# A change to a kernel

A Trainium2 kernel in raw Bass. Each change is traced through the code before it is run; then its result is given, and at the end why.

## The inputs

From the reference program:

~~~python
kernel_name = 'mk_flamingo_gated_d1_seqx_r4_28e059'
~~~

The reference program's inputs, by name, type and shape:

~~~text
x: float32 [16, 256, 512]
ctx_2048: float32 [16, 256, 512]
g_xattn: float32 [1]
g_ffn: float32 [1]
L0_xattn_time_decay: float32 [512]
L0_xattn_time_first: float32 [512]
L0_ffn_router: float32 [512, 8]
L0_ffn_w_up_gate: float32 [8, 512, 704]
L0_ffn_w_down: float32 [8, 352, 512]
L0_ffn_shared_w_up_gate: float32 [512, 2816]
L0_ffn_shared_w_down: float32 [1408, 512]
~~~

## The kernel

This version passes the check below. Parts that the changes do not touch are left out, as marked.

~~~python
from collections import namedtuple
from contextlib import ExitStack
import concourse.bass as bass
from concourse import mybir
F32, F16, U32 = mybir.dt.float32, mybir.dt.float16, mybir.dt.uint32
ALU, ACT, AX = mybir.AluOpType, mybir.ActivationFunctionType, mybir.AxisListType
P = 128
BATCH, STEPS, D = 16, 256, 512
KT = D // P
TILES = BATCH * STEPS // P
UNITS = BATCH
UT = STEPS // P
UN = UT * P
# ... lines 14 to 17 left out
E, TOPK, I, J = 8, 2, 352, 1408
# ... lines 19 to 30 left out
NPOS = NTOK * TOPK // P + E - 1
START = [max(0, NPOS - ET * (E - e)) for e in range(E)]
HOMES = 3
STAGED = 8
LOAD_AHEAD = 4
SECOND = 5
TABLE_AT = 9
SECOND_AT = {2: [0], 3: [1, 2], 4: [3], 5: [4], 6: [5, 6], 7: [7], 8: [8, 9], 9: [10]}
EARLY = 2
EARLY_SLOTS = [(v, m) for v in (12, 13, 14) for m in (0, 5, 7, 10)][:WCH]
EARLY_AT = {slot: q for q, slot in enumerate(EARLY_SLOTS)}
EARLY_LOAD_AT = {((v, m + 1) if m + 1 < JT else (v + 1, 0)): q + 2 for q, (v, m) in enumerate(EARLY_SLOTS) if q + 2 < WCH}
SMALL = 9728
TABS = 6
PSTEPS = 8
PMADE = 10
CMADE = 6 + 6 + 4 + E - 1
HELD = 3
PE_TURNED = 2
SQ = 32
FIRST_HELD = UNITS - HELD
HTILES = HELD * UT
SP_N = 3
LOOP = (1, 6)
FIRST_AT = {
    "stats_x": (-21, -16),
    "norm_k": (-19, -13),
    "turn_k": (-18, -12),
    "exp_k": (-18, -12),
    "factors": (-16, -10),
    "turn_v": (-16, -10),
    "load_v": (-16, -10),
    "den": (-14, -9),
    "num": (-13, -8),
    "divide": (-12, -7),
    "turn_y": (-11, -6),
    "add_y": (-10, -5),
    "norm_x2": (-9, -4),
    "split_x": (-8, -3),
    "logits": (-6, -1),
    "choose": (-6, 1),
# ... lines 72 to 97 stand in the diff
UP_LO_AT = {(-2, 7): [0], (-2, 9): [1], (-1, 2): [2], (-1, 4): [3], (-1, 5): [4], (-1, 9): [5], (-1, 10): [6],
            (0, 0): [7], (0, 2): [8], (0, 4): [9], (0, 5): [10]}
DN_HI_AT = {(0, 5): [0], (0, 6): [1], (0, 7): [2], (0, 9): [3], (0, 10): [4, 5], (1, 0): [6], (1, 1): [7],
            (1, 3): [8], (1, 5): [9], (1, 6): [10]}
DN_LO_AT = {(0, 7): [0], (0, 8): [1], (0, 9): [2], (0, 10): [3], (1, 0): [4, 5], (1, 2): [6, 7], (1, 4): [8],
            (1, 5): [9], (1, 7): [10]}
W_LOAD_AT = {(-2, 6): [4, 5], (-2, 9): [6, 7], (-1, 1): [8], (-1, 2): [9, 10]}
D_LOAD_AT = {(0, 3): range(0, 4), (0, 4): range(4, 8), (0, 5): range(8, JT)}
class Unit(namedtuple("Unit", "n i")):
    @property
    def v(self):
        return 2 * self.n + self.i
    @property
    def par(self):
        return self.i % 2
    @property
    def half(self):
        return self.n + self.i // 2
    @property
    def fixed(self):
        return isinstance(self.n, int)
    def shift(self, d):
        return Unit(self.n, self.i + d)
    def exists(self):
        return not self.fixed or 0 <= self.v < UNITS
    def tile(self, k):
        return UT * self.v + k
class Route(namedtuple("Route", "i base c0 nt at")):
    @property
    def pre(self):
        return self.nt + 2
    @property
    def end(self):
        return self.base + self.pre + 8
def group_route(g):
    return Route(g, 14 * g, GT * g, GT, 0)
LAST = [Route(GROUPS - 1, 14 * (GROUPS - 1), TILES - GT, UT, 0), Route(GROUPS, 14 * (GROUPS - 1) + 12, TILES - UT, UT, UT)]
def turned_by_pe(u):
    return u.fixed and u.v < PE_TURNED
def tiles_at(stage, u, s):
    found = []
    for table, first in ((FIRST_AT, True), (STAGE_AT, False)):
        for k, o in enumerate(table[stage]):
            v = u.shift(-(o // JT))
            if o % JT == s and v.exists() and turned_by_pe(v) == first:
                found.append((v, k))
    return found
def key(u, s):
    return (u.v, s) if u.fixed else None
def build(nc, x, ctx_in, g_x, g_f, t_decay, t_first, router, w_ug, w_dn, s_ug, s_dn, out):
    es = ExitStack()
    with es:
        def sb(name, shape, dt):
            return es.enter_context(nc.sbuf_tensor(name, shape, dt))
        def pb(name, shape):
            return es.enter_context(nc.psum_tensor(name, shape, F32))
        def sem(name):
            return es.enter_context(nc.semaphore(name))
        xhl_d = nc.dram_tensor("xhl_d", (NTOK, 2 * D), F16, kind="Internal").ap()
        moe_d = nc.dram_tensor("moe_d", (NTOK + 4 * P, D), F32, kind="Internal").ap()
        k_d = nc.dram_tensor("k_d", (P, D), F32, kind="Internal").ap()
        y_d = nc.dram_tensor("y_d", (P, D), F32, kind="Internal").ap()
        slot_d = nc.dram_tensor("slot_d", (TRASH + TOPK * NTOK, 2), F32, kind="Internal").ap()
        acc = sb("acc", [P, TILES * D], F32)
        wreg = sb("wreg", [P, JT * 3 * 1024], F16)
        HW = JT * 2 * UN
        hreg = sb("hreg", [P, 3 * HW], F16)
        xT = sb("xT", [P, 2, 2, KT, UN], F16)
        srng = sb("srng", [P, 3, UN], F32)
        wkv = sb("wkv", [P, 7700], F32)
        wsp = hreg[:, 2 * HW:2 * HW + 2 * (1024 + 3 * D)].bitcast(F32)
        sU = wreg[:, 0:JT * 2048].rearrange("p (m g h k c) -> p m g h k c", m=JT, g=2, h=2, k=KT)
        sD = wreg[:, JT * 2048:JT * 3072].rearrange("p (j h c) -> p j h c", j=JT, h=2)
        hh = hreg[:, :].rearrange("p (u j h t) -> p u j h t", u=3, j=JT, h=2)
        ust = ([acc[:, (16 + 2 * m) * D:(18 + 2 * m) * D] for m in range(8)] +
               [hreg[:, HW + 2048 * r:HW + 2048 * (r + 1)].bitcast(F32) for r in range(2)] + [wsp[:, 0:1024]])
        ust = [t.rearrange("p (g k c) -> p g k c", g=2, k=KT) for t in ust]
        dst = ([acc[:, (12 + j) * D:(13 + j) * D] for j in range(4)] +
               [acc[:, (8 + j) * D:(9 + j) * D] for j in range(4)] +
               [wsp[:, 1024 + D * j:1024 + D * (j + 1)] for j in range(3)])
        at = [0]
        def carve(words):
            a = wkv[:, at[0]:at[0] + words]
            at[0] += words
            return a
        ctxb = [carve(D) for _ in range(2)]
        kbuf = carve(D)
        ek = carve(D)
        scan_in = carve(2 * KT * SEG).rearrange("p (n k s) -> p n k s", n=2, k=KT)
        scan_out = carve(2 * KT * SEG).rearrange("p (n k s) -> p n k s", n=2, k=KT)
        nd = carve(2 * D).rearrange("p (n k t) -> p n k t", n=2, k=KT)
        y_of_nd = nd[:, 0].rearrange("p k t -> p (k t)")
        decay = carve(KT * SEG).rearrange("p (k s) -> p k s", k=KT)
        xln = [carve(D) for _ in range(2)]
        x16 = [carve(D).bitcast(F16) for _ in range(2)]
        assert at[0] == 7700
        UW = 2 * 2 * KT * I
        EW = UW + IT * 2 * D
        home = acc[:, 0:HOMES * EW // 2].bitcast(F16).rearrange("p (n c) -> p n c", n=HOMES)
        eU = [home[:, n, 0:UW].rearrange("p (g h k c) -> p g h k c", g=2, h=2, k=KT) for n in range(HOMES)]
        eD = [home[:, n, UW:EW].rearrange("p (j h c) -> p j h c", j=IT, h=2) for n in range(HOMES)]
        at[0] = 0
        xg = [xT[:, 0].rearrange("p h k t -> p (h k t)")[:, 2 * D * r:2 * D * (r + 1)] for r in range(2)]
        xg += [carve(D).bitcast(F16) for r in range(2)]
        xgT = carve(4 * KT * P).bitcast(F16).rearrange("p (r h k t) -> p r h k t", r=4, h=2, k=KT)
        ostage = [carve(D) for _ in range(3)]
# ... lines 204 to 219 left out
        assert fr[0] <= FIRST_HELD * UT * D
        wst = [acc[:, 2 * EW // 2 + D * r:2 * EW // 2 + D * (r + 1)] for r in range(2)]
        assert 2 * EW // 2 + 2 * D <= SMALL
# ... lines 223 to 250 left out
        wst += wst + [freed(D) for _ in range(SECOND - 2)]
        assert fr[0] <= HOMES * EW // 2
        sUw = wreg[:, 0:JT * 2048].bitcast(F32)
        wst += [sUw[:, D * r:D * (r + 1)] for r in range(STAGED)]
        sums = sUw[:, STAGED * D:(STAGED + HTILES) * D].rearrange("p (j c) -> p j c", j=HTILES)
# ... lines 256 to 292 left out
        PT = pb("PT", [P, 512])
# ... lines 294 to 299 left out
        x_in = [[sem(f"x_in{p}{k}") for k in range(UT)] for p in range(2)]; v_in = [sem(f"v_in{r}") for r in range(2)]
        bn_done = [sem(f"bn{n}") for n in range(2)]; inv_done = [sem(f"inv{n}") for n in range(2)]
        k_out = sem("k_out"); k_in = sem("k_in"); y_out = sem("y_out"); y_in = sem("y_in")
# ... lines 303 to 306 left out
        rcp_done = sem("rcp_done"); y_done = sem("y_done"); y_turned = sem("y_turned"); x2_done = sem("x2_done")
        xln_ready = sem("xln_ready"); xhi_ready = sem("xhi_ready"); xlo_ready = sem("xlo_ready")
# ... lines 309 to 337 left out
                return []
            return [(n + EARLY, q) for q in range(WCH) if (q // 2 if q < 6 else q - 3) == m]
        ew_in = [sem(f"ew_in{r}") for r in range(2 + SECOND + STAGED)]
        ew_hi = sem("ew_hi"); ew_lo = sem("ew_lo")
        eup_ready = sem("eup_ready"); esilu_done = sem("esilu_done"); eh_ready = sem("eh_ready")
        ehhi_ready = sem("ehhi_ready"); ehlo_ready = sem("ehlo_ready")
        eh_turned = sem("eh_turned"); edown_ready = sem("edown_ready"); ostaged = sem("ostaged")
        rows_added = [sem(f"rows_added{r}") for r in range(2)]; moe_started = sem("moe_started")
        sums_in = sem("sums_in")
        combined = sem("combined"); out_stored = sem("out_stored")
        def acc_tile(c):
            return acc[:, bass.ds(c * D, D)]
        block = es.enter_context(nc.Block())
        x_rows, ctx_rows, out_rows = (t.rearrange("b t d -> (b t) d") for t in (x, ctx_in, out))
        ug_v = s_ug.rearrange("(k p) (g m c) -> p g m k c", p=P, g=2, m=JT)
        dn_v = s_dn.rearrange("(j p) c -> p j c", p=P)
        MOE_PARTS = FIRST_HELD + 1
        EARLY_PARTS = 11
        up_set = [(PU[0], PU[1]), (PU[2], PL)]
        def ring_of(u, m):
            n = JT * u.v + m
            if m >= SP_N:
                return n - SP_N + 1
            if u.fixed and u.v == 0:
                return None
            return JT * (u.v - 1) + max(q for q in range(JT) if q % SP_N == m) + 1
        @block.sync
        def _(sp):
            def wait_alone(s, v):
                sp.wait_ge(s, v)
                sp.sem_inc(sp_waits, 1)
            def load_x(u, k):
                c = u.tile(k)
                sp.dma_start(acc_tile(c), x_rows[bass.ds(c * P, P), :]).then_inc(x_in[u.par][k], 16)
            def load_blocks(buf, rows, landed):
                for q in range(P // SQ):
                    sp.dma_start(buf[q * SQ:(q + 1) * SQ, :].rearrange("p (k b j) -> p k b j", k=KT, j=SQ),
                                 rows.rearrange("(b i) (k q j) -> q i k b j", i=SQ, k=KT, j=SQ)[q]).then_inc(landed, 16)
            def store_k(c):
                wait_alone(k_norm, c + 1)
                sp.dma_start(k_d, kbuf).then_inc(k_out, 16)
            def load_k(c):
                wait_alone(k_out, 16 * (c + 1 - UT * PE_TURNED))
                load_blocks(kbuf, k_d, k_in)
# ... lines 382 to 390 stand in the diff
                else:
                    load_blocks(ctxb[r], ctx_rows[bass.ds(c * P, P), :], v_in[r])
            def load_u(m):
                for g in range(2):
                    sp.dma_start(ust[m][:, g], ug_v[:, g, m]).then_inc(wu_in[m], 16)
            def load_d(j):
                sp.dma_start(dst[j], dn_v[:, j]).then_inc(wd_in[j], 16)
            def turn_and_store(u, k):
                c = u.tile(k)
                wait_alone(xlo_ready, c + 1)
                if not (u.fixed and u.v < 2):
                    wait_alone(up_ready, JT * (u.v - 1))
                sp.dma_start_transpose(
                    xT[:, u.par, :, :, k * P:(k + 1) * P].rearrange("p h k t -> p (h k) t"), x16[k]).then_inc(x_turned[k], 16)
                sp.dma_start(xhl_d[bass.ds(c * P, P), :], x16[k]).then_inc(xhl_stored[k], 16)
            def start_sums(u):
                wait_alone(down_added, UT * u.v + UT)
                sp.dma_start(moe_d[bass.ds(u.v * UN, UN), :].rearrange("(j p) d -> p j d", p=P),
                             acc[:, bass.ds(u.v * UT * D, UT * D)].rearrange("p (j d) -> p j d", j=UT)).then_inc(moe_started, 16)
            def load_chunk(e, q):
                w = WCH * e + q
                r = chunk_home(w)[0]
                if e == 0 and w >= 2:
                    sp.wait_ge(ew_lo, w - 1)
                elif e == 1:
                    sp.wait_ge(ew_lo, max(WCH, w - SECOND + 1))
                elif w >= EARLY * WCH + STAGED:
                    sp.wait_ge(ew_lo, w - STAGED + 1)
                if q < 2 * KT:
                    k, g = q // 2, q % 2
                    sp.dma_start(wst[r][:, 0:I], w_ug[e, k * P:(k + 1) * P, g * I:(g + 1) * I]).then_inc(ew_in[r], 16)
                else:
                    j = q - 2 * KT
                    sp.dma_start(wst[r][0:IM[j], :], w_dn[e, j * P:j * P + IM[j], :]).then_inc(ew_in[r], 16)
            def unit(u, first=0):
# ... lines 426 to 435 stand in the diff
                            load_ctx(v.tile(k) + 2, k)
                    for m in W_LOAD_AT.get(key(u, s), ()):
                        load_u(m)
                    for v, k in tiles_at("split_x", u, s):
                        turn_and_store(v, k)
                        if v.shift(2).exists():
                            if u.fixed and u.v in (1, 2):
                                sp.wait_ge(wd_lo, 5 if u.v == 1 and k == 0 else 6 if u.v == 1 else JT)
                                sp.wait_ge(wu_lo, JT)
# ... lines 445 to 452 stand in the diff
                        load_d(j)
                    if key(u, s) == (0, 7):
                        sp.wait_ge(pmade, PMADE)
                        sp.dma_start(moe_d[NTOK - HTILES * P:NTOK + 4 * P, :].rearrange("(p a) (b c) -> p (a b) c", p=P, c=P),
                                     zeros[:, :].unsqueeze(1).to_broadcast([P, (HTILES + 4) * KT, P])).then_inc(moe_started, 16)
            for k in range(UT):
                load_x(Unit(0, 0), k)
                load_ctx(k, k)
            load_u(0)
            for k in range(UT):
                load_x(Unit(0, 1), k)
            for m in range(1, 4):
                load_u(m)
            unit(Unit(0, -2), 1)
            for v in range(-1, 2):
                unit(Unit(0, v))
            with sp.Fori(*LOOP) as n:
                for i in range(2):
                    unit(Unit(n, i))
            for v in range(2 * LOOP[1], UNITS - 1):
                if v == EARLY_SLOTS[0][0]:
                    sp.wait_ge(moe_started, 16 * EARLY_PARTS)
                    for q in range(2):
                        load_chunk(0, q)
                unit(Unit(0, v))
            def turn_slots(t):
                sp.wait_ge(gathered[t % 4], 16 * (t // 4 + 1))
                if t >= 4:
                    wait_alone(eup_ready, t - 3)
                sp.dma_start_transpose(xgT[:, t % 4].rearrange("p h k t -> p (h k) t"), xg[t % 4]).then_inc(xg_turned[t % 4], 16)
            sp.wait_ge(moe_started, 16 * MOE_PARTS)
            for q in range(WCH):
                load_chunk(1, q)
            for t in range(4):
                turn_slots(t)
            sp.wait_ge(up_ready, JT * UNITS)
            for t in range(LOAD_AHEAD):
                for e, q in chunks_at(t):
                    load_chunk(e, q)
            for t in range(NPOS):
                if t + 4 < NPOS:
# ... lines 494 to 496 left out
            for r in range(2):
                sp.wait_ge(rows_added[r], 16 * ((NPOS + 1 - r) // 2))
            held = FIRST_HELD * UN
            sp.dma_start(sums, moe_d[held:NTOK, :].rearrange("(j p) d -> p j d", p=P)).then_inc(sums_in, 16)
            for lo in range(0, held, held // 2):
                sp.dma_start(out_rows[lo:lo + held // 2, :].rearrange("(p a) d -> p (a d)", p=P),
                             moe_d[lo:lo + held // 2, :].rearrange("(p a) d -> p (a d)", p=P)).then_inc(out_stored, 16)
            for c in range(FIRST_HELD * UT, TILES):
                sp.wait_ge(combined, HTILES)
                sp.wait_ge(down_added, c + 1)
                sp.dma_start(out_rows[c * P:(c + 1) * P, :], acc[:, c * D:(c + 1) * D]).then_inc(out_stored, 16)
            sp.wait_ge(out_stored, 16 * (2 + HTILES))
            sp.wait_ge(moe_started, 16 * MOE_PARTS)
            for r in range(2):
                sp.wait_ge(xhl_stored[r], 16 * UNITS)
            sp.wait_ge(slots_sent, 16 * TOPK * TILES)
        @block.gpsimd
        def _(pool):
# ... lines 515 to 539 left out
            def wait_alone(s, v):
                pool.wait_ge(s, v)
                pool.sem_inc(pool_waits, 1)
# ... lines 543 to 552 left out
            def factors(c):
# ... lines 554 to 591 left out
            def unit(u, first=0):
                for s in range(first, JT):
# ... lines 594 to 597 left out
                    for v, k in tiles_at("factors", u, s):
                        factors(v.tile(k))
                    for v, k in tiles_at("den", u, s):
                        add_den(v.tile(k))
                    for v, k in tiles_at("num", u, s):
                        add_num(v.tile(k))
                    for v, k in tiles_at("add_y", u, s):
# ... lines 605 to 611 left out
                    for v, k in tiles_at("stats_x", u, s):
# ... lines 613 to 668 left out
            for r in LAST:
                for t in range(UT):
# ... lines 671 to 703 left out
        def _(act):
# ... lines 705 to 714 left out
            def wait_alone(s, v):
                act.wait_ge(s, v)
                act.sem_inc(act_waits, 1)
# ... lines 718 to 727 left out
            def norm_k(c):
# ... lines 729 to 732 left out
            def exp_k(c):
# ... lines 734 to 736 left out
                act.activation(ek, PT[:, :], ACT.Exp).then_inc(ek_ready, 1)
            def norm_x2(u, k):
                c = u.tile(k)
                if not (u.fixed and u.v == 0):
                    wait_alone(xlo_ready, c - 1)
# ... lines 742 to 744 left out
                act.activation(xln[k], acc_tile(c), ACT.Identity, bias=nmr[:, 1:2], scale=rstd[:, 1:2]).then_inc(xln_ready, 1)
                act.activation(x16[k][:, 0:D], acc_tile(c), ACT.Identity, bias=nmr[:, 1:2],
# ... lines 747 to 762 left out
            def hidden_hi(u, m, buf):
                n = JT * u.v + m
                r = m % SP_N
                if m == 0:
# ... lines 767 to 770 left out
                    elif buf < 2:
                        act.wait_ge(down_ready, UT * (u.v - 1))
# ... lines 773 to 779 left out
            def unit(u, first=0, also=None):
                for s in range(first, JT):
                    for v, k in tiles_at("norm_x2", u, s):
                        norm_x2(v, k)
                    for v, k in tiles_at("norm_k", u, s):
                        norm_k(v.tile(k))
                    for v, k in tiles_at("exp_k", u, s):
                        exp_k(v.tile(k))
# ... lines 788 to 854 left out
        def _(pe):
# ... lines 856 to 859 left out
            def turn_k(u, k):
# ... lines 861 to 866 left out
                turn(PT, kbuf).then_inc(k_turned, 1)
            def turn_v(u, k):
# ... lines 869 to 875 left out
            def turn_y(u, k):
# ... lines 877 to 879 left out
                turn(PT, y_of_nd).then_inc(y_turned, 1)
            def logits(u, k):
# ... lines 882 to 902 left out
            def up_pair(u, m, attend, attend_late):
                n = JT * u.v + m
                r = m % SP_N
                if m == 0:
                    for k in range(UT):
# ... lines 908 to 922 left out
                                           start=(kt == 0 and a + b == 0), stop=(kt == KT - 1 and a == 1))
                            done += 1
                mm.then_inc(up_ready, 1)
            def turn_table():
                pe.wait_ge(slots_back, 16)
                pe.wait_ge(v_used, TILES)
                pe.wait_ge(psteps, PSTEPS + 2)
                pe.matmul(PR[:, 0:NPOS], tokt[:, :, 0], Pm, start=True, stop=False)
                pe.matmul(PR[:, 0:NPOS], lane, spare, start=False, stop=False)
                pe.matmul(PR[:, 0:NPOS], ones, spare_at, start=False, stop=True).then_inc(slots_turned, 1)
                pe.matmul(PR[:, NPOS:2 * NPOS], tokt[:, :, 1], Pm, start=True, stop=True).then_inc(slots_turned, 1)
            def count_all():
                r = LAST[1]
                pe.wait_ge(rsteps, r.base + r.pre + 2)
                pe.matmul(PL[0:E * ET, 0:E], pref[:, 1, 0:E * ET], ohx[:, 0, :], start=True, stop=True).then_inc(counts_ready, 1)
            def place_homes():
                pe.wait_ge(psteps, PSTEPS)
                pe.matmul(PL[0:1, E:E + NPOS], home_of, Pm, start=True, stop=True).then_inc(homes_turned, 1)
                pe.matmul(PL[0:1, E + NPOS:E + 2 * NPOS], one, Pm, start=True, stop=True).then_inc(homes_turned, 1)
            def down_block(u, j):
                if u.fixed and u.v == 0:
                    pe.wait_ge(wd_lo, j + 1)
                elif j == 0:
                    pe.wait_ge(down_added, UT * u.v)
                pe.wait_ge(hlo_ready, JT * u.v + j + 1)
                for t in range(UT):
                    for a, b in ((0, 0), (0, 1), (1, 0)):
                        mm = pe.matmul(PD[t][:, :], hh[:, u.par, j, a, t * P:(t + 1) * P], sD[:, j, b, :],
                                       start=(j == 0 and a + b == 0), stop=(j == JT - 1 and a == 1))
                    if j == JT - 1:
                        mm.then_inc(down_ready, 1)
            def unit(u, first=0):
                for s in range(first, JT):
                    for v, k in tiles_at("turn_k", u, s):
                        if turned_by_pe(v):
                            turn_k(v, k)
                    def attend():
                        for v, k in tiles_at("turn_v", u, s):
                            if turned_by_pe(v):
                                turn_v(v, k)
# ... lines 963 to 969 stand in the diff
                            if u.v == UNITS - 1 and s == 5:
                                place_homes()
                        elif u.par == 1 and s == 8 and not (u.fixed and u.v < 0):
                            positions(group_route(u.half), UT * u.v + 3)
                    def attend_late():
                        for v, k in tiles_at("turn_y", u, s):
                            if turned_by_pe(v):
                                turn_y(v, k)
                    if u.fixed and u.v < 0:
                        attend()
                        attend_late()
                    else:
                        if u.fixed and u.v == UNITS - 1 and s == TABLE_AT:
                            turn_table()
                        up_pair(u, s, attend, attend_late)
                    if s > 0 and not (u.fixed and not 1 <= u.v <= FIRST_HELD):
                        down_block(u.shift(-1), s - 1)
                        if s == JT - 1:
                            down_block(u.shift(-1), s)
            pe.wait_ge(pmade, PMADE)
            pe.wait_ge(tab_in, 32)
            pe.transpose(PR[:, 0:2 * KT], tab_rows, ident[0:2 * KT, 0:2 * KT]).then_inc(tab_turned, 1)
            unit(Unit(0, -2), 1)
            for v in range(-1, 2):
                unit(Unit(0, v))
            with pe.Fori(*LOOP) as n:
                for i in range(2):
                    unit(Unit(n, i))
            for v in range(2 * LOOP[1], UNITS):
                unit(Unit(0, v))
            def home_at(t):
                return pe.value_load(homes[0:1, t:t + 1], min_val=0, max_val=HOMES - 1)
            def weights(h, lo, rows, cols):
                return home[0:rows, bass.ds(h, 1), lo:lo + cols].rearrange("p n c -> p (n c)")
            def expert_up(t, h, between):
                for e in range(E):
                    if START[e] == t:
                        pe.wait_ge(ew_lo, WCH * (e + 1))
                pe.wait_ge(xg_turned[t % 4], 16 * (t // 4 + 1))
                if t >= 2:
# ... lines 1010 to 1028 left out
            def expert_down(t, h):
# ... lines 1030 to 1032 left out
                for m in range(IT):
                    M = IM[m]
                    for a, b in ((0, 0), (0, 1), (1, 0)):
                        mm = pe.matmul(PD[t % 2][:, :], ehT[0:M, t % 2, a, m * P:(m + 1) * P],
                                       weights(h, UW + (m * 2 + b) * D, M, D),
                                       start=(m == 0 and a + b == 0), stop=(m == IT - 1 and a == 1))
                mm.then_inc(edown_ready, 1)
            def held_down(u, t):
                PX = (PD, (PT, PR))[u % 2][t]
                if u == UNITS - 1:
                    pe.wait_ge(down_added, UT * (u - 2) + t + 1)
# ... lines 1044 to 1053 left out
            pe.wait_ge(down_added, FIRST_HELD * UT)
# ... lines 1055 to 1066 left out
            for u in range(FIRST_HELD + 1, UNITS):
                if u % 2 == 0:
                    pe.wait_ge(ostaged, NPOS)
                for t in range(UT):
                    held_down(u, t)
        @block.vector
        def _(dve):
            def wait_alone(s, v):
                dve.wait_ge(s, v)
                dve.sem_inc(dve_waits, 1)
            def decay_table():
                dve.wait_ge(exps, 2)
                dve.tensor_copy(decay[:, :, 3:SEG], decay[:, :, 2].unsqueeze(2).to_broadcast([P, KT, SEG - 3])).then_inc(tabs, 1)
                dve.tensor_copy(decay[:, :, 1], decay[:, :, 2]).then_inc(tabs, 1)
                dve.memset(decay[:, :, 0], 0.0).then_inc(tabs, 1)
                dve.memset(lt[:, :], 0.0).then_inc(tabs, 1)
                dve.memset(topv[:, :], 0.0).then_inc(tabs, 1)
                dve.wait_ge(tabs, TABS - 1)
            def gate_table():
                dve.wait_ge(exps, 4)
                dve.tensor_scalar(gates[:, 0:1], gates[:, 3:4], 1.0 / (WS * HS), None, ALU.mult).then_inc(tabs, 1)
                dve.wait_ge(rhi, 1)
                dve.scalar_tensor_tensor(out=rt_w[:, 1], in0=rt_f[:, :, :], scalar=WS, in1=rt_w[:, 0],
                                         op0=ALU.mult, op1=ALU.subtract).then_inc(rlo, 1)
                dve.wait_ge(tabs, TABS)
            dve.wait_ge(tab_turned, 1)
            dve.tensor_scalar(e12[:, 1, :], PR[:, 0:KT], 0.0, None, ALU.min).then_inc(consts, 1)
            dve.tensor_scalar(e12[:, 0, :], PR[:, 0:KT], 0.0, -1.0, ALU.max, ALU.mult).then_inc(consts, 1)
            def stats(c, n):
                if not (isinstance(c, int) and c == 0):
                    wait_alone(inv_done[n], 3 * c)
                dve.bn_stats(bn[:, n, :], acc_tile(c)).then_inc(bn_done[n], 1)
                wait_alone(bn_done[n], 2 * c + 1)
                dve.bn_aggr(mv[:, n, :], bn[:, n, :]).then_inc(bn_done[n], 1)
            def stats_x(u, k):
                wait_alone(x_in[u.par][k], 16 * (u.half + 1))
                stats(u.tile(k), 0)
            def den(u, k):
                c = u.tile(k)
                v = PR[:, :].rearrange("p (k t) -> p k t", k=KT)
                dve.wait_ge(k2_ready, c + 1)
                if k == 0:
                    dve.memset(scan_in[:, :, :, 0], 0.0).then_inc(carried, 1)
                    dve.memset(nd[:, 1, :, 0], 1.0).then_inc(nd_ready, 1)
                else:
                    dve.wait_ge(scanned, c)
                    dve.tensor_copy(scan_in[:, :, :, 0], scan_out[:, :, :, P]).then_inc(carried, 1)
# ... lines 1114 to 1121 stand in the diff
                    dve.wait_ge(summed, c)
                dve.tensor_tensor_scan(scan_out[:, 1].rearrange("p k s -> p (k s)"), decay.rearrange("p k s -> p (k s)"),
                                       scan_in[:, 1].rearrange("p k s -> p (k s)"), 0.0, ALU.mult, ALU.add).then_inc(scanned_d, 1)
            def turn_v(u, k):
                c = u.tile(k)
                dve.wait_ge(v_used, c)
                dve.wait_ge(v_in[k], 64 * (u.v + 1) - 48 * PE_TURNED)
                dve.transpose(PR[:, :], ctxb[k]).then_inc(v_turned, 1)
            def turn_k(c):
                wait_alone(k_in, 64 * (c + 1 - UT * PE_TURNED))
                dve.wait_ge(x2_done, c - 1)
                dve.transpose(PT[:, :], kbuf).then_inc(k_turned, 1)
            def turn_y(u, k):
                c = u.tile(k)
                wait_alone(y_in, 64 * (c + 1 - UT * PE_TURNED))
                if u.fixed and u.v == UNITS - 1 and k == 1:
# ... lines 1138 to 1144 stand in the diff
                dve.tensor_tensor(scan_in[:, 0, :, 1:SEG], v, scan_in[:, 1, :, 1:SEG], ALU.mult).then_inc(v_used, 1)
                dve.wait_ge(v_used, c + 1)
                dve.tensor_tensor_scan(scan_out[:, 0].rearrange("p k s -> p (k s)"), decay.rearrange("p k s -> p (k s)"),
                                       scan_in[:, 0].rearrange("p k s -> p (k s)"), 0.0, ALU.mult, ALU.add).then_inc(scanned, 1)
            def divide(c):
                wait_alone(summed_d, c + 1)
                dve.reciprocal(nd[:, 1], nd[:, 1]).then_inc(rcp_done, 1)
                dve.wait_ge(rcp_done, c + 1)
                dve.wait_ge(summed, c + 1)
                dve.tensor_tensor(nd[:, 0], nd[:, 0], nd[:, 1], ALU.mult).then_inc(y_done, 1)
            def add_y(c):
                dve.wait_ge(y_turned, c + 1)
                dve.scalar_tensor_tensor(out=acc_tile(c), in0=PT[:, :], scalar=gates[:, 2:3], in1=acc_tile(c),
                                         op0=ALU.mult, op1=ALU.add).then_inc(x2_done, 1)
                wait_alone(x2_done, c + 1)
                stats(c, 1)
            def split_x(u, k):
                c = u.tile(k)
                dve.wait_ge(xln_ready, c + 1)
                dve.wait_ge(xhi_ready, c + 1)
                dve.tensor_tensor(x16[k][:, D:2 * D], xln[k], x16[k][:, 0:D], ALU.subtract).then_inc(xlo_ready, 1)
            def choose_experts(c):
                dve.wait_ge(logits_ready, c + 1)
                dve.tensor_reduce(lt[:, :], PL[:, 0:2 * E].rearrange("p (n e) -> p e n", n=2), AX.X, ALU.add).then_inc(logits_taken, 1)
                wait_alone(logits_taken, c + 1)
                dve.max(top8[:, :], lt[:, :]).then_inc(top_steps, 1)
                wait_alone(top_steps, 4 * c + 1)
                dve.max_index(top8i[:, :], top8[:, :], lt[:, :]).then_inc(top_steps, 1)
                dve.wait_ge(top_steps, 4 * c + 2)
                dve.tensor_copy(topv[:, bass.ds(2 * c, 2)], top8[:, 0:2]).then_inc(top_steps, 1)
                dve.tensor_copy(topi[:, bass.ds(2 * c, 2)], top8i[:, 0:2]).then_inc(top_steps, 1)
            def hidden(u, m):
                n = JT * u.v + m
                r = m % SP_N
                dve.wait_ge(silu_done, n + 1)
                dve.scalar_tensor_tensor(out=srng[:, r, :], in0=PU[r][:, UN:2 * UN], scalar=HS / WS, in1=srng[:, r, :],
                                         op0=ALU.mult, op1=ALU.mult).then_inc(h_ready, 1)
            def hidden_lo(u, m, buf):
                n = JT * u.v + m
                r = m % SP_N
                dve.wait_ge(hlo_ready, n)
# ... lines 1186 to 1282 left out
            def unit(u, first=0, also=None):
                for s in range(first, JT):
                    if not (u.fixed and u.v < 0):
                        w = u if s > 0 else u.shift(-1)
                        if w.exists():
                            hidden(w, (s - 1) % JT)
                        if u.fixed and u.v == UNITS - 1 and s >= 2:
                            hidden_lo(u, s - 2, 2)
                    if s == 0 and not (u.fixed and not 2 <= u.v < FIRST_HELD + 2):
                        for t in range(UT):
                            add_down(UT * (u.v - 2) + t, t, PD)
                    for v, k in tiles_at("turn_y", u, s):
                        if not turned_by_pe(v):
                            turn_y(v, k)
                    for v, k in tiles_at("add_y", u, s):
                        add_y(v.tile(k))
                    for v, k in tiles_at("choose", u, s):
                        if k == 1 and not (u.fixed and u.v == UNITS - 1):
                            choose_experts(v.tile(k))
                    if u.fixed and u.v == UNITS - 1 and s == 0:
                        choose_experts(TILES - 1)
                    for v, k in tiles_at("stats_x", u, s):
                        stats_x(v, k)
                    for v, k in tiles_at("split_x", u, s):
                        split_x(v, k)
                    for v, k in tiles_at("turn_k", u, s):
                        if not turned_by_pe(v):
                            turn_k(v.tile(k))
                    for v, k in tiles_at("divide", u, s):
                        divide(v.tile(k))
                    for v, k in tiles_at("den", u, s):
                        if v.fixed and v.v == 0 and k == 0:
                            decay_table()
                        den(v, k)
                    for v, k in tiles_at("num", u, s):
                        num(v, k)
                        if v.fixed and v.v == 0 and k == 0:
                            gate_table()
                    for v, k in tiles_at("turn_v", u, s):
                        if not turned_by_pe(v):
                            turn_v(v, k)
                    for v, k in tiles_at("choose", u, s):
                        if k == 0:
                            choose_experts(v.tile(k))
# ... lines 1327 to 1333 stand in the diff
                        if u.v == UNITS - 1 and s == 10:
                            place_drains()
                        if u.v == UNITS - 1 and s == 6:
                            place_experts()
# ... lines 1338 to 1344 stand in the diff
                            if u.fixed and u.v == UNITS - 3:
# ... lines 1346 to 1354 stand in the diff
            unit(Unit(0, -2), 1)
            for v in range(-1, 2):
                unit(Unit(0, v))
            with dve.Fori(*LOOP) as n:
                for i in range(2):
                    unit(Unit(n, i))
            def weights_lo(e, q):
                w = WCH * e + q
                r = chunk_home(w)[0]
                dve.wait_ge(ew_hi, w + 1)
                if q < 2 * KT:
                    hi, lo = (eU[e % HOMES][:, q % 2, a, q // 2] for a in range(2))
                    dve.scalar_tensor_tensor(out=lo, in0=wst[r][:, 0:I], scalar=WS, in1=hi,
                                             op0=ALU.mult, op1=ALU.subtract).then_inc(ew_lo, 1)
                else:
                    j = q - 2 * KT
                    hi, lo = (eD[e % HOMES][0:IM[j], j, a] for a in range(2))
                    dve.scalar_tensor_tensor(out=lo, in0=wst[r][0:IM[j], :], scalar=WS, in1=hi,
                                             op0=ALU.mult, op1=ALU.subtract).then_inc(ew_lo, 1)
            def early_lo(v, m):
                if (v, m) in EARLY_AT:
                    weights_lo(0, EARLY_AT[v, m])
            for v in range(2 * LOOP[1], UNITS - 1):
                unit(Unit(0, v), 0, lambda m: early_lo(v, m))
            def second_lo(m):
                for q in SECOND_AT.get(m, ()):
                    weights_lo(1, q)
            unit(Unit(0, UNITS - 1), 0, second_lo)
            end = Unit(0, UNITS - 1)
            hidden(end, JT - 1)
            hidden_lo(end, JT - 2, 2)
            hidden_lo(end, JT - 1, 2)
            def expert_hidden(t):
                dve.wait_ge(esilu_done, t + 1)
                dve.scalar_tensor_tensor(out=eh[:, t % 2, 0:I], in0=up_set[t % 2][1][:, 0:I], scalar=HS / WS,
                                         in1=eh[:, t % 2, 0:I], op0=ALU.mult, op1=ALU.mult).then_inc(eh_ready, 1)
            def expert_lo(t):
                dve.wait_ge(ehhi_ready, t + 1)
                dve.tensor_tensor(ehT[:, t % 2, 1, :], PR[:, 0:IT * P], ehT[:, t % 2, 0, :], ALU.subtract).then_inc(ehlo_ready, 1)
            for t in range(NPOS + 1):
                if t == 2:
                    add_down(FIRST_HELD * UT, 0, (PT, PR))
# ... lines 1397 to 1401 left out
            add_down(FIRST_HELD * UT + 1, 1, (PT, PR))
            wait_alone(down_added, FIRST_HELD * UT + 2)
            dve.wait_ge(sums_in, 16)
            for t in range(HTILES):
                c = FIRST_HELD * UT + t
                dve.tensor_tensor(acc_tile(c), sums[:, t], acc_tile(c), ALU.add).then_inc(combined, 1)
            dve.wait_ge(combined, HTILES)
            for c in range(FIRST_HELD * UT + 2, TILES):
                add_down(c, c % UT, (PD, (PT, PR))[c // UT % 2])
_INS = ["x", "ctx_2048", "g_xattn", "g_ffn", "L0_xattn_time_decay", "L0_xattn_time_first", "L0_ffn_router",
        "L0_ffn_w_up_gate", "L0_ffn_w_down", "L0_ffn_shared_w_up_gate", "L0_ffn_shared_w_down"]
def kernel(**inputs):
# ... lines 1414 to 1418 left out
    for name in _INS:
        a = np.ascontiguousarray(inputs[name])
        arrays[f"in_{name}"] = a
        args.append(nc.dram_tensor(f"in_{name}", a.shape, mybir.dt.from_np(a.dtype), kind="ExternalInput").ap())
    args.append(nc.dram_tensor("out_0", (BATCH, STEPS, D), F32, kind="ExternalOutput").ap())
    build(nc, *args)
    return run(nc, [arrays], core_ids=[0]).results[0]["out_0"]
~~~

## The check

Each version is built for the chip and then run in the instruction-level simulator with its race detector on. The run must end, and the outputs must be finite and agree with the reference within bounds. A version can fail by a data race, a semaphore race, a deadlock, NaN or inf, wrong values, a read of memory that it has not written, or a refusal by the build. The simulator fills memory that was never written with NaN and refuses most reads of bytes that still belong to an earlier tile.

## Change 1, to the kernel above

~~~diff
--- before.py
+++ after.py
@@ -72,26 +72,26 @@
     "store_k": (), "load_k": (), "store_y": (), "load_y": (),
 }
 STAGE_AT = {
-    "stats_x": (-24, -19),
-    "norm_k": (-23, -17),
-    "store_k": (-23, -17),
-    "load_k": (-22, -16),
-    "turn_k": (-19, -13),
-    "exp_k": (-18, -12),
-    "factors": (-18, -12),
-    "turn_v": (-18, -12),
-    "load_v": (-17, -11),
-    "den": (-16, -11),
-    "num": (-15, -10),
-    "divide": (-14, -9),
-    "store_y": (-14, -9),
-    "load_y": (-13, -8),
-    "turn_y": (-11, -5),
-    "add_y": (-10, -5),
-    "norm_x2": (-9, -4),
-    "split_x": (-8, -3),
-    "logits": (-6, -1),
-    "choose": (-6, 4),
+    "stats_x": (-24, -20),
+    "norm_k": (-23, -19),
+    "store_k": (-23, -19),
+    "load_k": (-22, -18),
+    "turn_k": (-19, -16),
+    "exp_k": (-18, -14),
+    "factors": (-17, -13),
+    "turn_v": (-18, -13),
+    "load_v": (-17, -10),
+    "den": (-16, -12),
+    "num": (-15, -11),
+    "divide": (-14, -10),
+    "store_y": (-13, -9),
+    "load_y": (-12, -8),
+    "turn_y": (-9, -6),
+    "add_y": (-9, -6),
+    "norm_x2": (-7, -4),
+    "split_x": (-6, -3),
+    "logits": (-4, -1),
+    "choose": (-4, 3),
 }
 UP_HI_AT = {(-2, 5): [0], (-2, 7): [1], (-2, 8): [2], (-2, 10): [3], (-1, 1): [4], (-1, 4): [5], (-1, 5): [6],
             (-1, 6): [7], (-1, 9): [8], (-1, 10): [9], (0, 1): [10]}
@@ -382,9 +382,10 @@
             def store_y(c):
                 wait_alone(y_done, c + 1)
                 sp.dma_start(y_d, y_of_nd).then_inc(y_out, 16)
-            def load_y(c):
+            def load_y(c, k):
+                wait_alone(xlo_ready, c - 1)
                 wait_alone(y_out, 16 * (c + 1 - UT * PE_TURNED))
-                load_blocks(y_of_nd, y_d, y_in)
+                load_blocks(xln[k], y_d, y_in)
             def load_ctx(c, r):
                 if isinstance(c, int) and c < UT * PE_TURNED:
                     sp.dma_start(ctxb[r], ctx_rows[bass.ds(c * P, P), :]).then_inc(v_in[r], 16)
@@ -426,10 +427,12 @@
                 for s in range(first, JT):
                     if s == 1 and not (u.fixed and not 2 <= u.v < FIRST_HELD + 2):
                         start_sums(u.shift(-2))
+                    for v, k in tiles_at("store_y", u, s):
+                        store_y(v.tile(k))
                     for v, k in tiles_at("load_k", u, s):
                         load_k(v.tile(k))
                     for v, k in tiles_at("load_y", u, s):
-                        load_y(v.tile(k))
+                        load_y(v.tile(k), k)
                     for v, k in tiles_at("load_v", u, s):
                         if v.shift(1).exists():
                             wait_alone(v_turned, v.tile(k) + 1)
@@ -445,8 +448,6 @@
                             load_x(v.shift(2), k)
                     for v, k in tiles_at("store_k", u, s):
                         store_k(v.tile(k))
-                    for v, k in tiles_at("store_y", u, s):
-                        store_y(v.tile(k))
                     if key(u, s) in EARLY_LOAD_AT:
                         load_chunk(0, EARLY_LOAD_AT[key(u, s)])
                     for j in D_LOAD_AT.get(key(u, s), ()):
@@ -963,7 +964,7 @@
                         for v, k in tiles_at("logits", u, s):
                             logits(v, k)
                         if u.fixed and u.v >= UNITS - 2:
-                            if s == (7 if u.v == UNITS - 2 else 1):
+                            if s == (8 if u.v == UNITS - 2 else 1):
                                 positions(LAST[u.par], TILES - 1 + u.par)
                             if u.v == UNITS - 1 and s == 3:
                                 count_all()
@@ -1114,8 +1115,11 @@
                     dve.sem_inc(nd_ready, 1)
                 dve.wait_ge(v_turned, c + 1)
                 dve.wait_ge(nd_ready, c + 1)
-                if not (u.fixed and u.v == 0 and k == 0):
-                    dve.wait_ge(y_turned, c)
+                if u.fixed and u.v <= PE_TURNED and not (u.v == PE_TURNED and k > 0):
+                    if c > 0:
+                        dve.wait_ge(y_turned, c)
+                else:
+                    wait_alone(y_out, 16 * (c - UT * PE_TURNED))
                 dve.tensor_tensor(nd[:, 0], v, nd[:, 1], ALU.mult).then_inc(d_used, 1)
                 dve.wait_ge(carried, c + 1)
                 if not (u.fixed and u.v == 0 and k == 0):
@@ -1138,7 +1142,7 @@
                     dve.wait_ge(x2_done, c)
                 else:
                     dve.wait_ge(ek_ready, c + 2)
-                dve.transpose(PT[:, :], y_of_nd).then_inc(y_turned, 1)
+                dve.transpose(PT[:, :], xln[k]).then_inc(y_turned, 1)
             def num(u, k):
                 c = u.tile(k)
                 v = PR[:, :].rearrange("p (k t) -> p k t", k=KT)
@@ -1327,7 +1331,7 @@
                     if u.fixed and u.v >= UNITS - 2:
                         if s == (5 if u.v == UNITS - 2 else 0):
                             route_choices(LAST[u.par])
-                        if s == (8 if u.v == UNITS - 2 else 1):
+                        if s == (9 if u.v == UNITS - 2 else 1):
                             route_slots(LAST[u.par])
                         if u.v == UNITS - 1 and s == 4:
                             place_tiles()
@@ -1338,7 +1342,7 @@
                         if u.v == UNITS - 1 and s == 9:
                             slot_indices()
                     elif u.par == 1 and not (u.fixed and u.v < 0):
-                        if s == 7:
+                        if s == 4:
                             route_choices(group_route(u.half))
                         if s == 9:
                             take_positions(group_route(u.half))
@@ -1346,9 +1350,9 @@
                                 count_slots(group_route(u.half))
                                 address_slots(group_route(u.half))
                     elif not (u.fixed and u.v < 2):
-                        if s == 5:
+                        if s == 3:
                             count_slots(group_route(u.half - 1))
-                        if s == 7:
+                        if s == 4:
                             address_slots(group_route(u.half - 1))
                     if also is not None:
                         also(s)
~~~

### Trace

1. Hunks in order.
 - `STAGE_AT`: new step offsets for units v >= 2. With JT = 1408/128 = 11, tile (v, k) runs a stage at absolute step 11v + o.
 - `load_y(c, k)`: the blocks of `y_d` now land in `xln[k]` instead of `y_of_nd`, and a wait `xlo_ready >= c - 1` is added. The semaphore `y_in` is unchanged.
 - SP `unit`: `store_y` moves ahead of `load_k` and `load_y`.
 - PE: `positions(LAST[0])` moves from s 7 to 8.
 - DVE `den`: for c >= 5 the wait before writing `nd[:, 0]` changes from `y_turned >= c` to `y_out >= 16 * (c - 4)`.
 - `turn_y`: transposes `xln[k]` into PT.
 - Routing: `route_slots` goes 8 to 9, `route_choices` 7 to 4, `count_slots` 5 to 3, `address_slots` 7 to 4.

2. Is the new operand legal? `xln[k]` is carved as D = 512 fp32 words, the same size and type as `y_of_nd`. The transpose keeps its SBUF-to-PSUM form, and the four-block rearrange of a [128, 512] view still works. Legal.

3. Is `xln[k]` free when `load_y` writes it? Its earlier reader is `split_x` of tile c-2, the same k. `wait_alone(xlo_ready, c - 1)` means tiles 0 to c-2 are split. For c = 4 the value is 3, so tile 2 has left `xln[0]`; for c = 5 it is 4, tile 3. A middle tile, c = 20, gives 19, tile 18. That line closes it.

4. Can `norm_x2(c)` overwrite `xln[k]` before `turn_y(c)` has read it? ACT normalises the x2 tile, which `add_y` makes after `dve.wait_ge(y_turned, c + 1)`. The exact ACT wait is in lines 742 to 744, left out. By the dataflow, `stats(c, 1)` follows `x2_done`, so the statistics come later than the transpose.

5. Is `nd[:, 0]` free at `den(c)`? At c = 4 the branch `u.v <= PE_TURNED` with k = 0 waits `y_turned >= 4`, the four PE turns. At c = 5 it waits `y_out >= 16`, the store of tile 4; at c = 6, 32; at c = 31, 432. From tile 4 on, only the store reads the finished y in `nd[:, 0]` now, so a landed store frees it. For c = 0, `if c > 0` skips the wait. Correct values.

6. PT order for a loop unit: `turn_y(v,0)` at -9, `turn_k(v+1,0)` at -8, its exp at -7, `turn_y(v,1)` at -6, `turn_k(v+1,1)` at -5, exp at -3. `turn_k` waits `x2_done >= c - 1`, tile c-2. `turn_y` waits `ek_ready >= c + 2`, which for k = 1 is tile (v+1,0), exp at -7. At the hand-over, `turn_k(2,1)` is at step 6, as is `add_y(1,1)`; `add_y` stands earlier in DVE's `unit`. No cycle and no overlap.

7. PR and `ctxb`: `turn_v` at -18, -13 waits `v_used >= c`; `num` of the earlier tile is at -22 and -15. `load_v` at -17, -10 follows `v_turned`. Ordered.

8. `norm_k` k = 1 now shares step -19 with `turn_k` k = 0, both s = 3. DVE's work before it at s = 3 is `hidden(u, 2)` and the k = 1 `choose`, fed from earlier steps, so no ring of waits shows. The ACT wait itself is in lines 729 to 732, left out.

9. Routing: `choose` k = 1 runs at s = 3 of its own unit, and `route_choices` at s = 4 follows on the same queue. `positions` at s = 8 waits for tile (v+1, 0), whose logits and choice are at s = 7. For unit 14, `positions` at 8 precedes `route_slots` at 9. SP's tile loads at (1,5) need `wd_lo >= 5`, reached at (1,0). Sound on the printed lines.

10. What about `y_in`? It is one semaphore: each `load_blocks` raises it four times by 16, and `turn_y` waits `64 * (c + 1 - UT * PE_TURNED)`. In the earlier version the load of c+1 needed its store, so `y_done`, so `den(c+1)`, which waited `y_turned >= c + 1`, which needed `y_in` for c. That kept one load in flight. The removed wait was the link.

11. Does another line now hold `load_y(5)` back until load 4 has landed? Unit 2, absolute steps:
 - `den(4)` 6, `divide(4)` 8, `store_y(4)` 9, `load_y(4)` 10;
 - `den(5)` 10, waiting only for `y_out >= 16`;
 - `divide(5)` 12, `store_y(5)` 13, `turn_y(4)` 13, `load_y(5)` 14.
 
 DVE finishes `divide(5)` before it reaches its `y_in >= 64` wait. SP then stores tile 5, waits `y_out >= 32`, and issues `load_y(5)`. Its other guard is `xlo_ready >= 4`, which covers tiles 0 to 3 and says nothing about load 4. SP's waits between are on `k_norm`, `k_out`, `v_turned` and `y_done(5)`; none follows `y_in` or `y_turned` of tile 4.

12. Could queue order rescue it? Both loads are issued by SP, but the Trainium skill states that completion is not FIFO per issuing engine, and that two DMAs in flight on one semaphore let a threshold pass before the first has landed. Load 4's four transfers and load 5's four can all be open, so increments from load 5 may fill the 64. `turn_y(4)` could then read `xln[0]` before all its blocks are in. The buffers are doubled, the semaphore is not; `v_in[k]` and `x_in[par][k]` are doubled.

13. Does it also hit odd to even? `load_y(6)` waits `xlo_ready >= 5`, and SP's `turn_and_store` for tile 5, at -3 and so before the next load at -1, waits `xlo_ready >= 6`. Tile 5 is therefore turned first. Only the k = 0 / k = 1 pair is exposed, in every unit from 2 to 15.

14. Ranking: the unordered increments of `y_in` against the wait in `turn_y(4)` are structural and are met first. The data race on `xln[0]` follows from the same missing order, and stale values would be a further result. No deadlock was found. The forecast is that the race detector reports a semaphore race on `y_in`.

Verdict before the run: it fails with a semaphore race (chance of passing: 12 in 100).

### Result

The version failed with a data race.

~~~text
RaceCondition: Single-core race (core 0)
WRITE(y_d) without proper synchronization with prior op READ(y_d) that updates y_in to 1680, but this WRITE only waited on y_in >= 1664. Both are SDMA packets (numbered per (queue, engine) ring, over the whole run, in the order their producers registered them): prior is packets on HWDGE queue of SP (qSPDynamicHW) engines 0,1,2,3,4,5,6,7,8,9,10,11,12,13,14,15 (#534 on engine 0); current is packets on HWDGE queue of SP (qSPDynamicHW) engines 0,1,2,3,4,5,6,7,8,9,10,11,12,13,14,15 (#541 on engine 0): the two DMAs spray these bytes over their engines differently (or the simulator does not know whic [cut]
Prior Instruction I-768 :  SP DMACopy out=[dt.float32@wkv_set+5652:[[7700, 32], [32, 16], [1, 32]]] in=[dt.float32@y_d_set:[[128, 128], [16384, 4], [1, 32]]] queue=qSPDynamicHW mode=Copy oob_is_err=True cce_op=AluOpType.bypass single_packet=False ant_dge_precooked=False  update:S[y_in]+=16
Current Instruction I-781 :  SP DMACopy out=[dt.float32@y_d_set:[[512, 128], [1, 512]]] in=[dt.float32@wkv_set+4112:[[7700, 128], [1, 512]]] queue=qSPDynamicHW mode=Copy oob_is_err=True cce_op=AluOpType.bypass single_packet=False ant_dge_precooked=True  update:S[y_out]+=16
~~~

## Trying a fix

The forecast in step 14 names another failure. The message's WRITE, I-781, is a `store_y`; the prior READ, I-768, is the first block of a `load_y`. Since 1664 is 64 * 26, the value 1680 belongs to tile 30, so the write is tile 31's store. Its only engine wait is `y_done`: `divide(31)` stands at -10, before `turn_y(30)` at -9 waits `y_in >= 1728`. The old `y_turned` wait in `den`, replaced by `y_out`, supplied the order. For earlier pairs `store_k(v+1,0)` follows `load_y(v,0)` in the rings and `load_k` waits for it; unit 15 has no successor. The message's engine text is cut. With one `y_d`, a repair must order each store after the previous load. Waiting in `store_y` frees `y_d`, also separates the loads of step 10, and leaves the second buffer useful. `k_d` likely keeps its order through `k_norm`.

~~~diff
--- before.py
+++ after.py
@@ -381,4 +381,6 @@
                 load_blocks(kbuf, k_d, k_in)
             def store_y(c):
+                if not (isinstance(c, int) and c == UT * PE_TURNED):
+                    wait_alone(y_in, 64 * (c - UT * PE_TURNED))
                 wait_alone(y_done, c + 1)
                 sp.dma_start(y_d, y_of_nd).then_inc(y_out, 16)
~~~

`store_y(31)` now waits `y_in >= 1728`, all four blocks of load 30, and every later load follows that wait, so its increments come after those counted by `turn_y`. Tile 4 has no prior load and skips it. SP waits only for DMAs it issued earlier, so no ring of waits arises. The remaining risk is a second fault in units 14 and 15, such as the moved routing steps, which the first stop may have hidden; a pass is more likely. Chance of passing: 77 in 100.

The patched version passed the check.

The run confirms that the added wait clears the reported race on `y_d`; the patched version was not run on a chip. It cures the fault: each store from tile 5 on waits until the previous tile's load has landed. It gives up overlap of that load with the next store, which one `y_d` does not allow. "also separates the loads of step 10" claims too much: those were already ordered through `y_out`. The remark on `k_d` guesses at `norm_k`, which is left out.

## Why change 1 failed

The rule is the DMA page's: DMAs are not ordered across the 16 engines, so a store may write before an earlier load on another engine has read. Before the change, `dve.wait_ge(y_turned, c)` in `den` put the full `y_in` count of tile c-1 ahead of `y_done` for tile c. The new `y_out` wait shows that the store of tile c-1 has landed, not its load. A chip could therefore overwrite y before it is read (not run).

The trace in hindsight. Step 1 named `y_d` only as a source, and no step asked when it may be overwritten. Step 5 said "a landed store frees it", true of `nd[:, 0]` only. Steps 10 and 11 found the lost link, that the load of c+1 had depended on `y_turned` of c, but applied it to `y_in` alone; `sp.dma_start(y_d, y_of_nd)` following `load_blocks(xln[k], y_d, y_in)` shows the overwrite.

Step 12 quotes the page rightly, but its conclusion is false. `load_y(5)` waits for `y_out` of `store_y(5)`, issued after load 4 on the same SP rings. These shapes give 16 engines each, and the DMA page says that a semaphore increment lands only after every earlier write from that engine. So load 4 and its increments have landed before load 5 starts. The page's non-FIFO example is a later DMA on fewer engines, and its shared-semaphore warning needs both DMAs in flight. Step 11's "none follows `y_in` or `y_turned` of tile 4" misses the same order: the `k_out` wait of `load_k(6)` counts a store issued after load 4 on the same rings, and `load_y(5)`'s own wait on `y_out >= 32` also holds it back until load 4 has landed. Step 14's ranking and the forecast of a semaphore race on `y_in` fall with it.

Step 13's "in every unit from 2 to 15" falls with step 12. For the overwrite of `y_d` it is too wide as well, since `k_out` covers the units before 15. The patched version keeps the shared `y_in`.

To carry over. When a wait is weakened so that a second tile may be in flight, list every buffer on the path, the DRAM bounce buffer included, and check that its next write is ordered after the previous load's reads, by a wait for that load's completion or for that of a later DMA on the same rings, unless the write is a DMA on the load's own queue and the two spray these bytes over their engines alike; check the last tile, where neighbouring DMAs that gave order by chance are absent.
